# Two layers: selective scan and retention, each with a mixture of experts

A Trainium2 kernel in raw Bass, and a series of changes to it. Each change is traced through the code, then its result is given.

The first layer runs a selective scan over eight blocks of 256 tokens, and each of the four compute engines runs its own `main` of sixteen steps per block. In a step the Tensor engine forms scan inputs in `bank[0:4]`, ScalarE writes decay factors to `abar`, the Vector engine scans into `zb` and multiplies by the C rows in `bank[4]`, and GpSimd adds the two halves, which `y_sum` accumulates in `bank[5]`. During those steps `pro1`, `pro2`, `pro3` and their ScalarE and GpSimd partners prepare the next block, while `finish`, `down` and `down_a` complete the previous one through `yg` and `bank[6]`. Counting semaphores order all of this, several of them seeded by GpSimd at the start so that the first waits pass. Expert routing, a retention layer and a second expert stage over 48 slot tiles follow.

## The inputs

The reference program's inputs, by name, type and shape:

~~~text
L0_attn_X: float32 [8, 256, 128]
L0_attn_ln_g: float32 [128]
L0_attn_ln_b: float32 [128]
L0_attn_W_up1: float32 [256, 128]
L0_attn_conv_w: float32 [256, 1, 4]
L0_attn_conv_b: float32 [256]
L0_attn_W_ll: float32 [288, 256]
L0_attn_b_ll: float32 [288]
L0_attn_A_log: float32 [256, 16]
L0_attn_W_up2: float32 [256, 128]
L0_attn_W_down: float32 [128, 256]
L0_attn_b_down: float32 [128]
L0_ffn_Wr: float32 [128, 8]
L0_ffn_W1: float32 [8, 128, 512]
L0_ffn_b1: float32 [8, 512]
L0_ffn_W2: float32 [8, 512, 128]
L0_ffn_b2: float32 [8, 128]
L1_attn_Wq: float32 [8, 16, 16]
L1_attn_Wk: float32 [8, 16, 16]
L1_attn_Wv: float32 [8, 16, 16]
L1_attn_W1: float32 [128, 128]
L1_attn_W2: float32 [128, 128]
L1_attn_gn_w: float32 [128]
L1_attn_gn_b: float32 [128]
L1_ffn_Wr: float32 [128, 16]
L1_ffn_br: float32 [16]
L1_ffn_W1: float32 [16, 128, 512]
L1_ffn_b1: float32 [16, 512]
L1_ffn_W2: float32 [16, 512, 128]
L1_ffn_b2: float32 [16, 128]
~~~

## The kernel

This version passes the check below. Parts that the changes do not touch are left out, as marked.

~~~python
from contextlib import ExitStack
import concourse.bass as bass
from concourse import mybir
F32 = mybir.dt.float32
BF16 = mybir.dt.bfloat16
I32 = mybir.dt.int32
U32 = mybir.dt.uint32
ALU = mybir.AluOpType
ACT = mybir.ActivationFunctionType
AX = mybir.AxisListType
P = 128
NB, L = 8, 256
T = NB * L
NT = T // P
CH = 512
NC = T // CH
DI, N, K = 256, 16, 4
NH2 = DI // P
LP = L + K
HID = 512
HC = HID // P
E0, KTOP = 8, (T * 2) // 8
E1 = 16
SLOTT = 48
SLOTS = SLOTT * P
YLAG = 6
LAG = 3
HEADS, HD = 8, 16
SC = 384
EPS = 1e-5
PB = HID + P
NBITS = 30
class Chain:
    def __init__(self, eng, sem):
        self.eng, self.sem, self.n, self.calls = eng, sem, 0, 0
    def __call__(self, ins):
        ins.then_inc(self.sem, 1)
        self.n = self.n + 1
        self.calls += 1
        self.eng.wait_ge(self.sem, self.n)
    def loop(self, i, per):
        self.start, self.per, self.calls = self.n, per, 0
        self.n = self.start + i * per
    def end(self, count):
        assert self.calls == self.per, self.calls
        self.n = self.start + count * self.per
def layer_pair(nc, x, cf, mask_d, bits_i, bits_f, cols, conv_t, w_up1, w_up2, w_ll, a_log, a_log_t, w_down,
               wr0, w1_0, w2_0, b2_0, wq, wk, wv, wg, wo, wr1, br1, w1_1, w2_1, b_1, out):
    ctx = ExitStack()
    with ctx:
        def sb(name, shape, dt=F32):
            return ctx.enter_context(nc.sbuf_tensor(name, shape, dt))
        def sem(name):
            return ctx.enter_context(nc.semaphore(name))
        bank = [ctx.enter_context(nc.psum_tensor(f"bank{i}", [P, 512], F32)) for i in range(8)]
# ... lines 56 to 61 left out
        w2b = sb("w2b", [P, 2, HC, P])
        xm = sb("xm", [P, NH2, T])
        gate = sb("gate", [P, NH2, T])
        delta = sb("delta", [P, NH2, T])
        zbuf = sb("zbuf", [P, 4, 2, L])
# ... lines 67 to 71 left out
        xnf = xn[:, :, :].rearrange("p t d -> p (t d)")
        xcur = hb[:, 0:1024].rearrange("p (a h l) -> p a h l", a=2, h=NH2)
        xT = xnf[:, 0:1024].rearrange("p (a c d) -> p a c d", a=2, c=2)
        bcur = sb("bcur", [N, 2, L])
# ... lines 76 to 80 left out
        btok = sb("btok", [P, 2, 2, N])
        mcur = hb[:, 1024:2048].rearrange("p (a h l) -> p a h l", a=2, h=NH2)
        yg = xnf[:, 1024:2048].rearrange("p (a h l) -> p a h l", a=2, h=NH2)
        ident = sb("ident", [P, P])
# ... lines 85 to 92 left out
        NCOL = cols.shape[1]
# ... lines 94 to 153 left out
        xd = nc.dram_tensor("slots_in", [SLOTS, P], F32, kind="Internal").ap()
        yd = nc.dram_tensor("slots_out", [SLOTS, P], F32, kind="Internal").ap()
# ... lines 156 to 174 left out
        S = {n: sem(n) for n in names}
        block = ctx.enter_context(nc.Block())
        FFN = {0: dict(E=E0, e0=0, func=ACT.Gelu, col=C_B10), 1: dict(E=E1, e0=E0, func=ACT.Relu, col=C_B11)}
# ... lines 178 to 193 left out
        def slot_steps(eng, stages):
            def step(t, u):
                for lag, f in stages:
                    k = t - lag
                    if not isinstance(k, int) or 0 <= k < SLOTT:
                        f(k, (u - lag) % 4)
# ... lines 200 to 204 left out
            for t in range(SLOTT, SLOTT + 4):
                step(t, t % 4)
        def later(k, n):
            return not isinstance(k, int) or k >= n
        dve_at = {}
        @block.vector
        def _(dve):
            link = Chain(dve, S["dve_link"])
            V = nc.vector
            def bc(ap, n):
                return ap[:, :, None].broadcast_to([P, NT, n])
# ... lines 216 to 249 left out
            dve_at["inva"] = link.n
            with dve.Fori(0, NC) as j:
                link.loop(j, 5 * NH2)
                for h in range(NH2):
# ... lines 254 to 258 left out
                    link(V.scalar_tensor_tensor(out=hbuf[:, h, 3, :], in0=hbuf[:, h, 3, :], scalar=-1.0, in1=hbuf[:, h, 1, :],
                                                op0=ALU.add, op1=ALU.subtract))
                    link(V.tensor_tensor(d, d, hbuf[:, h, 3, :], ALU.subtract))
                    dve.wait_ge(S["ln_r"], j * 2 + h + 1)
                    link(V.tensor_tensor(d, d, hbuf[:, h, 2, :], ALU.add))
                    dve.sem_inc(S["psd_free"], 1)
                    dve.sem_inc(S["w_r"], 1)
            link.end(NC)
            dve_at["delta"] = link.n
            dve.wait_ge(S["psd_free"], 4 + 4 * NC)
            dve.sem_inc(S["xm_ready"], 1)
            def mult(b, s):
                n2, h = s // 2, s % 2
                dve.wait_ge(S["cbc_ready"], b * 8 + n2 + 1)
                dve.wait_ge(S["ab_free"], b * 16 + (s + 9))
                for r in range(2):
                    n = 2 * n2 + r
                    m = V.scalar_tensor_tensor(out=zb[:, s % 8, r, :], in0=zb[:, s % 8, r, :], scalar=inva[:, h, n:n + 1],
                                               in1=bank[4][:, r * L:(r + 1) * L], op0=ALU.mult, op1=ALU.mult)
                m.then_inc(S["p_ready"], 1)
            def finish(b, par):
                dve.wait_ge(S["m_evac"], b + 1)
                if later(b, 2):
                    dve.wait_ge(S["dn_ready"], b)
                link(V.tensor_tensor(yg[:, par, :, :], xm[:, :, bass.ds(b * L, L)], mcur[:, par, :, :], ALU.mult))
                dve.wait_ge(S["p_free"], b * 16 + (16 + 8))
                yf = yg[:, par, :, :].rearrange("p h l -> p (h l)")
                link(V.tensor_tensor(yf, bank[5][:, :], yf, ALU.subtract))
                dve.sem_inc(S["y_free"], 1)
                V.tensor_tensor(yg[:, par, :, :], yg[:, par, :, :], gate[:, :, bass.ds(b * L, L)], ALU.mult).then_inc(S["yg_ready"], 1)
            def main(b, par):
                for s in range(16):
                    dve.wait_ge(S["ab_ready"], b * 16 + s + 1)
                    dve.wait_ge(S["dw_ready"], b * 16 + s + 1)
                    dve.wait_ge(S["p_free"], b * 16 + s + 1)
                    for r in range(2):
                        m = V.tensor_tensor_scan(zb[:, s % 8, r, :], bank[s % 4][:, r * L:(r + 1) * L], abar[:, s % 8, r, :],
                                                 0.0, ALU.add, ALU.mult)
                    m.then_inc(S["ab_free"], 1)
                    if s >= 1:
                        mult(b, s - 1)
                    elif later(b, 1):
                        mult(b - 1, 15)
                    if s == 4 and later(b, 1):
                        finish(b - 1, 1 - par)
            main(0, 0)
            with dve.Fori(0, 3) as i:
                link.loop(i, 4)
                main(i * 2 + 1, 1)
                main(i * 2 + 2, 0)
            link.end(3)
            main(7, 1)
            mult(7, 15)
            finish(7, 1)
            dve.sem_inc(S["dve_done"], 1)
            for q in range(4):
                dve.wait_ge(S["pe_done"], q + 1)
                t = acc[:, 4 * q:4 * q + 4, :].rearrange("p t d -> p (t d)")
                V.tensor_tensor(t, t, bank[q % 2][:, :], ALU.add).then_inc(S["dve_done"], 1)
            def softmax(E, ready, at, nth):
                s = sc[:, :, 0:E]
                dve.wait_ge(S["pe_done"], ready)
                ps = at[:, 0:NT * E].rearrange("p (t e) -> p t e", t=NT)
                link(V.tensor_reduce(sm[:, 0, :], ps, AX.X, ALU.max))
                link(V.tensor_tensor(s, ps, bc(sm[:, 0, :], E), ALU.subtract))
                dve_at[nth] = link.n
                dve.wait_ge(S["exp_r"], 2 * NC + (1 if E == E0 else 2))
                link(V.tensor_reduce(sm[:, 1, :], s, AX.X, ALU.add))
                link(V.reciprocal(sm[:, 2, :], sm[:, 1, :]))
                link(V.tensor_tensor(s, s, bc(sm[:, 2, :], E), ALU.mult))
            softmax(E0, 5, bank[2], "smax0")
            s0 = sc[:, :, 0:E0]
            def per_e(ap):
                return ap[:, None, :].broadcast_to([P, NT, E0])
            tot = bank[3][:, 0:P].rearrange("p (t e) -> p t e", t=NT)
            link(V.memset(thr[:, :], 0))
            with dve.Fori(0, NBITS) as i:
                link.loop(i, 5)
                link(V.tensor_tensor(cand[:, :], thr[:, :], bis[:, bass.ds(i, 1), :].rearrange("p a e -> p (a e)"), ALU.bitwise_or))
                link(V.tensor_tensor(cmpb[:, :, :], s0, per_e(cand[:, :].bitcast(F32)), ALU.is_ge))
                dve.sem_inc(S["cnt_in"], 1)
                dve.wait_ge(S["cnt_out"], i + 1)
                link(V.tensor_reduce(cnt[:, :], tot.rearrange("p t e -> p e t"), AX.X, ALU.add))
                link(V.scalar_tensor_tensor(out=inc[:, :], in0=cnt[:, :], scalar=float(KTOP),
                                            in1=bfs[:, bass.ds(i, 1), :].rearrange("p a e -> p (a e)"),
                                            op0=ALU.is_ge, op1=ALU.mult))
                link(V.tensor_tensor(thr[:, :], thr[:, :], inc[:, :], ALU.bitwise_or))
# ... lines 346 to 371 left out
            dve.sem_inc(S["dve_done"], 1)
            def bias_rows(first):
                for q in range(4):
                    dve.wait_ge(S["pe_done"], first + q + 1)
                    t = acc[:, 4 * q:4 * q + 4, :].rearrange("p t d -> p (t d)")
                    V.tensor_tensor(t, t, bank[6 + q % 2][:, :], ALU.add).then_inc(S["dve_done"], 1)
# ... lines 378 to 445 left out
            G = NT * HEADS
            g0, g1, g2 = (hbuf[:, 1, k, 0:G] for k in range(3))
            def gb(ap):
                return ap[:, :, None].broadcast_to([P, G, HD])
# ... lines 450 to 473 left out
            def h_out(k, u):
                dve.wait_ge(S["hT_ps"], k + 1)
                if later(k, 2):
                    dve.wait_ge(S["y_ps"], k - 1)
                V.tensor_copy(hT[:, u % 2, :], bank[2 + u % 2][:, :]).then_inc(S["hT_sb"], 1)
            def y_out(k, u):
                dve.wait_ge(S["y_ps"], k + 1)
                if later(k, 4):
                    dve.wait_ge(S[f"y_st{u}"], (k - u) * 4)
                V.tensor_copy(ys[:, u, :], bank[6 + u % 2][:, 0:P]).then_inc(S["y_sb"], 1)
# ... lines 484 to 493 left out
        def _(sp):
            xv = x.rearrange("(t p) d -> p t d", p=P)
            for q in range(4):
                sp.dma_start(acc[:, 4 * q:4 * q + 4, :], xv[:, 4 * q:4 * q + 4, :]).then_inc(S["ld_x"], 16)
            for dst, src in ((ident[:, :], cf[:, 0:P]), (colv[:, :], cols), (cfs[:, :], cf[:, P:P + 401 + SLOTT]),
                             (abar[:, 0:4, :, :].rearrange("p a b l -> p (a b l)"), cf[:, P + 401 + SLOTT:])):
                sp.dma_start(dst, src).then_inc(S["ld_c"], 16)
            for k in range(K):
                sp.dma_start(convb[:, k, :], conv_t[k, :].partition_broadcast(P)).then_inc(S["ld_w"], 16)
            for dst, src in ((wup1, w_up1), (wup2, w_up2),
                             (wll[:, :, :], w_ll.rearrange("(h p) e -> p h e", p=P)),
                             (wdn[:, :, :], w_down.rearrange("(h p) e -> p h e", p=P)),
                             (nega[:, :, :], a_log.rearrange("(h p) n -> p h n", p=P)),
                             (invat[:, :], a_log_t), (wr0s[:, :], wr0), (b2s0[:, :], b2_0),
                             (bis[:, :, :], bits_i), (bfs[:, :, :], bits_f)):
                sp.dma_start(dst, src).then_inc(S["ld_w"], 16)
            with sp.Fori(0, E0 // 2) as i:
                for par in range(2):
                    e = i * 2 + par
                    sp.wait_ge(S["d_ready"], e * NC + 1)
                    sp.dma_start(w1b[:, par, :], w1_0[bass.ds(e, 1), :, :].rearrange("a p h -> p (a h)")).then_inc(S[f"w_ready{par}"], 16)
                    sp.dma_start(w2b[:, par, :, :].rearrange("p c d -> p (c d)"),
                                 w2_0[bass.ds(e, 1), :, :].rearrange("a p h -> p (a h)")).then_inc(S[f"w_ready{par}"], 16)
            sp.wait_ge(S["dve_done"], 7)
            for dst, src in ((maskd, mask_d), (wqs, wq), (wks, wk), (wvs, wv), (wgs, wg), (wos, wo),
                             (wr1s, wr1), (br1s, br1)):
                sp.dma_start(dst, src).then_inc(S["ld_late"], 16)
            for q in range(4):
                e = slice(4 * q, 4 * q + 4)
                sp.dma_start(w1r[:, e, :], w1_1.rearrange("e p h -> p e h")[:, e, :]).then_inc(S["ld_w1"], 16)
                sp.dma_start(w2r[:, e, :, :].rearrange("p e c d -> p e (c d)"),
                             w2_1.rearrange("e p h -> p e h")[:, e, :]).then_inc(S["ld_w1"], 16)
            sp.wait_ge(S["layer0"], 1)
            sp.dma_start(bias1, b_1).then_inc(S["ld_b"], 16)
            sp.wait_ge(S["b_split"], 1)
            sp.wait_ge(S["dve_done"], 17)
            for part, src in enumerate((bhi, bmid, blo)):
                sp.dma_start(b1p[part:part + 1, :, :], src[:, 0:HID]).then_inc(S["ld_bp"], 16)
                sp.dma_start(b2p[part:part + 1, :, :], src[:, HID:PB]).then_inc(S["ld_bp"], 16)
            sp.wait_ge(S["scattered"], 33 * 16)
            def load(k, u):
                if not isinstance(k, int):
                    sp.wait_ge(S["xT_ps"], k - 3)
                sp.dma_start(xs[:, u, :], xd[bass.ds(k * P, P), :]).then_inc(S[f"xs_in{u}"], 16)
            for u in range(4):
                load(u, u)
            with sp.Fori(0, SLOTT // 4 - 1) as i:
                for u in range(4):
                    load(i * 4 + (4 + u), u)
            for q in range(4):
                sp.wait_ge(S["combined"], 4 * q + 4)
                sp.dma_start(out.rearrange("(t p) d -> p t d", p=P)[:, 4 * q:4 * q + 4, :], acc[:, 4 * q:4 * q + 4, :]
                             ).then_inc(S["st_out"], 16)
            sp.wait_ge(S["st_out"], 64)
# ... lines 548 to 550 left out
                def up(k):
                    g = (i * 2 + f["e0"]) * NC + k
                    par = k // NC
                    if k % NC == 0:
                        pe.wait_ge(S[f"w_ready{par}"], i * 32 + (16 * f["e0"] + 32))
                    for c in range(HC):
                        pe.wait_ge(S["h_ready"], g * HC + c + 1)
                        pe.matmul(bank[c][:, :], w1b[:, par, c * P:(c + 1) * P], xnT[:, (k % NC) * CH:(k % NC + 1) * CH],
                                  start=True, stop=True).then_inc(S["u_ready"], 1)
                def down(k):
                    g = (i * 2 + f["e0"]) * NC + k
                    par = k // NC
                    pe.wait_ge(S["h_ready"], g * HC + 2 * HC)
                    pe.wait_ge(S["f_acc"], g + 1)
                    for tt in range(4):
                        for c in range(HC):
                            m = pe.matmul(bank[4 + k % 2][:, tt * P:(tt + 1) * P], hbuf[:, k % 2, c, tt * P:(tt + 1) * P],
                                          w2b[:, par, c, :], start=(c == 0), stop=(c == HC - 1))
                    m.then_inc(S["d_ready"], 1)
# ... lines 570 to 587 left out
        def _(pe):
            pe.wait_ge(S["ld_c"], 64)
            def transpose_norm(ready, free):
                for q in range(4):
                    pe.wait_ge(*ready)
                    if free(q):
                        pe.wait_ge(S["ps_free"], free(q))
                    for r in range(4):
                        m = pe.transpose(bank[q % 2][:, r * P:(r + 1) * P], src(4 * q + r), ident[:, :])
                    m.then_inc(S["ps_ready"], 1)
# ... lines 598 to 605 left out
            with pe.Fori(0, NC) as j:
                for q in range(4):
                    pe.wait_ge(S["psd_free"], j * 4 + q + 1)
                    h = q % 2
                    if q < 2:
# ... lines 611 to 616 left out
                    m.then_inc(S["psd_ready"], 1)
            pe.wait_ge(S["psd_free"], 4 * NC + 4)
            with pe.Fori(0, NC) as j:
                for h in range(NH2):
                    pe.wait_ge(S["psd_free"], j * 2 + (4 * NC + 4 + h - 1))
                    for kh in range(NH2):
                        m = pe.matmul(bank[h][:, :], wll[:, kh, h * P:(h + 1) * P], xm[:, kh, bass.ts(j, CH)],
                                      start=(kh == 0), stop=(kh == NH2 - 1))
                    m.then_inc(S["psd_ready"], 1)
            pe.wait_ge(S["psd_free"], 4 * NC + 4 + 2 * NC)
            DW, CB_, Y, M0, M1 = bank[0:4], bank[4], bank[5], bank[6], bank[7]
            def pro1(b, par):
                pe.wait_ge(S["xcur_ready"], b + 1)
                if not (isinstance(b, int) and b == 0):
                    pe.wait_ge(S["m_evac"], b)
                    pe.wait_ge(S["pro_bte"], b)
                    pe.wait_ge(S["dn_evac"], b - 1) if not (isinstance(b, int) and b == 1) else None
                for c in range(2):
                    for h in range(NH2):
                        pe.transpose(M0[:, c * DI + h * P:c * DI + (h + 1) * P], xcur[:, par, h, c * P:(c + 1) * P], ident[:, :])
                for w in range(2):
                    for h in range(NH2):
                        m = pe.matmul(M1[0:N, w * L:(w + 1) * L], wll[:, h, DI + w * N:DI + (w + 1) * N],
                                      xcur[:, par, h, :], start=(h == 0), stop=(h == NH2 - 1))
                m.then_inc(S["pro_x"], 1)
            def pro2(b, par):
                pe.wait_ge(S["pro_xe"], b + 1)
                pe.sem_inc(S["pe_past"], 1)
                for c in range(2):
                    m = pe.transpose(M0[:, c * N:(c + 1) * N], bcur[:, par, c * P:(c + 1) * P], ident[0:N, 0:N])
                m.then_inc(S["pro_bt"], 1)
            def pro3(b, par):
                pe.wait_ge(S["cb_ready"], b + 1)
                for h in range(NH2):
                    m = pe.matmul(M1[:, h * L:(h + 1) * L], invat[:, h * P:(h + 1) * P], cb[:, par, :], start=True, stop=True)
                m.then_inc(S["m_ready"], 1)
            def down(b, par, last):
                pe.wait_ge(S["yg_ready"], b + 1)
                pe.wait_ge(S["pro_bte"], 8 if last else b + 3)
                for h in range(NH2):
                    m = pe.matmul(M0[:, 0:L], wdn[:, h, :], yg[:, par, h, :], start=(h == 0), stop=(h == NH2 - 1))
                m.then_inc(S["dn_ready"], 1)
            def y_sum(b, s):
                n2, h = s // 2, s % 2
                pe.wait_ge(S["q_ready"], b * 16 + s + 1)
                if s == 0:
                    pe.wait_ge(S["y_free"], b + 1)
                pe.matmul(Y[:, h * L:(h + 1) * L], ident[:, :], zb[:, s % 8, 0, :], start=(s == 0), stop=(s == 15),
                          skip_group_check=True).then_inc(S["p_free"], 1)
            def c_rows(b, par, n2):
                pe.wait_ge(S["p_ready"], b * 16 + 2 * n2 + 2)
                for r in range(2):
                    m = pe.matmul(CB_[:, r * L:(r + 1) * L], selb[:, 2 * n2 + r, :], csp[:, par, :], start=True, stop=True)
                m.then_inc(S["cbc_ready"], 1)
            def main(b, par, more):
                first = isinstance(b, int) and b == 0
                pe.wait_ge(S["csp_lo"], b + 1)
                for s in range(16):
                    n2, h = s // 2, s % 2
                    if h == 0:
                        pe.wait_ge(S["bd_ready"], b * 8 + n2 + 1)
                    pe.wait_ge(S["ab_free"], b * 16 + s + 5)
                    o = DW[s % 4][:, :].rearrange("p (n t) -> p n t", n=2)
                    pe.matmul(o[:, :, 0:P + 1], xT[:, par, 0, h * P:(h + 1) * P], bd[:, par, 0, 2 * n2:2 * n2 + 2, :],
                              start=True, stop=False, skip_group_check=True)
                    pe.matmul(o[:, :, P:L], xT[:, par, 1, h * P:(h + 1) * P], bd[:, par, 1, 2 * n2:2 * n2 + 2, 0:P],
                              start=False, stop=True, skip_group_check=True).then_inc(S["dw_ready"], 1)
                    if h == 1 and s > 1:
                        c_rows(b, par, n2 - 1)
                    elif h == 1 and not first:
                        c_rows(b - 1, 1 - par, 7)
                    if s >= YLAG:
                        y_sum(b, s - YLAG)
                    elif not first:
                        y_sum(b - 1, s + 16 - YLAG)
                    if more:
                        if s == 1:
                            pro1(b + 1, 1 - par)
                        if s == 4:
                            pro2(b + 1, 1 - par)
                        if s == 8:
                            pro3(b + 1, 1 - par)
                    if s == 10 and not first:
                        down(b - 1, 1 - par, not more)
            pe.wait_ge(S["pool_done"], 1)
            pe.wait_ge(S["act_done"], 2)
            pro1(0, 0)
            pro2(0, 0)
            pro3(0, 0)
            main(0, 0, True)
            with pe.Fori(0, 3) as i:
                main(i * 2 + 1, 1, True)
                main(i * 2 + 2, 0, True)
            main(7, 1, False)
            c_rows(7, 1, 7)
            for s in range(16 - YLAG, 16):
                y_sum(7, s)
            pe.wait_ge(S["dn_evac"], 8)
            pe.wait_ge(S["yg_ready"], 8)
            for h in range(NH2):
                m = pe.matmul(M0[:, 0:L], wdn[:, h, :], yg[:, 1, h, :], start=(h == 0), stop=(h == NH2 - 1))
            m.then_inc(S["dn_ready"], 1)
            pe.wait_ge(S["dn_evac"], 9)
            ymt = z2p[:, :, :].rearrange("p b l -> p (b l)")
            for q in range(4):
                pe.wait_ge(S["dve_done"], 3 if q < 2 else 2 + q)
# ... lines 723 to 729 left out
            m.then_inc(S["pe_done"], 1)
            with pe.Fori(0, NBITS + 1) as i:
                pe.wait_ge(S["cnt_in"], i + 1)
                pe.matmul(bank[3][:, 0:P], onesb[:, :], cmpb[:, :, :], start=True, stop=True).then_inc(S["cnt_out"], 1)
# ... lines 734 to 774 left out
            def project(b, par):
                if not (isinstance(b, int) and b == 0):
                    pe.wait_ge(S["qk_sb"], b)
                pe.sem_inc(S["pe_past"], 1)
                for g in range(2):
                    for w, o in ((wqs, 0), (wks, L)):
                        m = pe.matmul(bank[4 + g][:, o:o + L], w[:, g, :], xnT[:, bass.ds(b * L, L)], start=True, stop=True)
                m.then_inc(S["qk_ps"], 1)
            def scores(b, par, h):
                g, hh = h // 4, h % 4
                o = slice(32 * hh, 32 * hh + 32)
                if h == 0:
                    pe.wait_ge(S["qk_sb"], b + 1)
                pe.wait_ge(S["pm_ready"], b * 8 + (h + 1))
                pe.matmul(bank[hh][:, 0:L], qk[o, par, g, 1, 0:P], qk[o, par, g, 0, :], start=True, stop=True)
                pe.matmul(bank[hh][:, L:SC], qk[o, par, g, 1, P:L], qk[o, par, g, 0, P:L], start=True, stop=True
                          ).then_inc(S["s_ready"], 1)
# ... lines 792 to 803 left out
            hh4 = lambda h: h % 4
            def attend(b, par, more):
                for h in range(HEADS):
                    scores(b, par, h)
                    if h >= 3:
                        retain(b, par, h - 3)
                    elif not (isinstance(b, int) and b == 0):
                        retain(b - 1, 1 - par, h + 5)
                    if h == 4 and more:
                        project(b + 1, 1 - par)
# ... lines 814 to 838 left out
            def expert(k):
                return pe.value_load(eidx[0:1, bass.ds(k, 1)], min_val=0, max_val=E1 - 1)
            def turn_x(k, u):
                pe.wait_ge(S[f"xs_in{u}"], (k - u) * 4 + 16)
                if later(k, 2):
                    pe.wait_ge(S["xT_sb"], k - 1)
                pe.transpose(bank[4 + u % 2][:, 0:P], xs[:, u, :], ident[:, :]).then_inc(S["xT_ps"], 1)
# ... lines 846 to 855 left out
            def turn_h(k, u):
                pe.wait_ge(S["h_sb"], k + 1)
                if later(k, 2):
                    pe.wait_ge(S["hT_sb"], k - 1)
                for c in range(HC):
                    m = pe.transpose(bank[2 + u % 2][:, c * P:(c + 1) * P], hs[:, u % 2, c * P:(c + 1) * P], ident[:, :])
                m.then_inc(S["hT_ps"], 1)
            def down(k, u):
                e = expert(k)
                if later(k, 2):
                    pe.wait_ge(S["y_sb"], k - 1)
                pe.sem_inc(S["pe_past"], 1)
                pe.matmul(bank[6 + u % 2][:, 0:P], onesb[0:3, :], b2p[:, bass.ds(e, 1), :], start=True, stop=False)
                pe.wait_ge(S["hT_sb"], k + 1)
                pe.sem_inc(S["pe_past"], 1)
                for c in range(HC):
                    m = pe.matmul(bank[6 + u % 2][:, 0:P], hT[:, u % 2, c * P:(c + 1) * P], w2r[:, bass.ds(e, 1), c, :],
                                  start=False, stop=(c == HC - 1))
                m.then_inc(S["y_ps"], 1)
            slot_steps(pe, ((0, turn_x), (1, up), (2, turn_h), (LAG, down)))
        @block.scalar
        def _(act):
# ... lines 878 to 889 left out
            def norm_sqrt(k):
                act.wait_ge(S["dve_link"], dve_at[k])
                nc.scalar.activation(st[:, 3, :], st[:, 2, :], ACT.Sqrt).then_inc(S["abs_r"], 1)
            norm_sqrt(0)
            norm_sqrt(1)
            with act.Fori(0, NC) as j:
                for q in range(4):
                    h = q % 2
                    act.wait_ge(S["psd_ready"], j * 4 + q + 1)
                    act.sem_inc(S["act_past"], 1)
                    if q < 2:
                        nc.scalar.activation(xm[:, h, bass.ts(j, CH)], bank[q][:, :], ACT.Silu,
                                             bias=colv[:, C_CB + h:C_CB + h + 1]).then_inc(S["psd_free"], 1)
                    else:
                        nc.scalar.activation(gate[:, h, bass.ts(j, CH)], bank[q][:, :], ACT.Silu).then_inc(S["psd_free"], 1)
            sp_t = hbuf
            with act.Fori(0, NC) as j:
                for h in range(NH2):
                    act.wait_ge(S["psd_ready"], j * 2 + (4 * NC + h + 1))
# ... lines 909 to 911 left out
                    act.wait_ge(S["abs_r"], j * 2 + (2 + h + 1))
                    nc.scalar.activation(sp_t[:, h, 1, :], sp_t[:, h, 0, :], ACT.Exp, scale=-1.0).then_inc(S["exp_r"], 1)
                    act.wait_ge(S["exp_r"], j * 2 + h + 1)
                    nc.scalar.activation(sp_t[:, h, 2, :], sp_t[:, h, 1, :], ACT.Ln, bias=1.0).then_inc(S["ln_r"], 1)
            def pro_a(b, par):
                act.wait_ge(S["pro_x"], b + 1)
                if not (isinstance(b, int) and b < 2):
                    act.wait_ge(S["dw_ready"], b * 16 - 16)
                    act.wait_ge(S["cb_ready"], b - 1)
                    act.wait_ge(S["cbc_ready"], b * 8 - 8)
                nc.scalar.activation(xT[:, par, :, :].rearrange("p c d -> p (c d)"), bank[6][:, :], ACT.Copy).then_inc(S["ee"], 1)
                nc.scalar.activation(bcur[:, par, :], bank[7][0:N, 0:L], ACT.Identity, bias=colv[0:N, C_BB:C_BB + 1]
                                     ).then_inc(S["ee"], 1)
                nc.scalar.activation(ccur[:, par, :], bank[7][0:N, L:2 * L], ACT.Identity, bias=colv[0:N, C_BC:C_BC + 1]
                                     ).then_inc(S["ee"], 1)
                act.wait_ge(S["ee"], b * 3 + 3)
                nc.scalar.activation(csp[0:N, par, :], ccur[:, par, :], ACT.Copy).then_inc(S["pro_xe"], 1)
                act.wait_ge(S["pro_xe"], b + 1)
                act.sem_inc(S["csp_hi"], 1)
            def pro_b(b, par):
                act.wait_ge(S["pro_bt"], b + 1)
                if not (isinstance(b, int) and b < 2):
                    act.wait_ge(S["bd_ready"], b * 8 - 8)
                nc.scalar.activation(btok[:, par, :, :].rearrange("p c n -> p (c n)"), bank[6][:, 0:2 * N], ACT.Copy
# ... lines 936 to 939 left out
                nc.scalar.activation(csp[64:64 + N, par, :], cres[:, 1, :], ACT.Copy).then_inc(S["csp_lo"], 1)
            def pro_c(b, par):
                act.wait_ge(S["m_ready"], b + 1)
                if not (isinstance(b, int) and b < 2):
                    act.wait_ge(S["yg_ready"], b - 1)
                nc.scalar.activation(mcur[:, par, :, :].rearrange("p h l -> p (h l)"), bank[7][:, :], ACT.Copy
                                     ).then_inc(S["m_evac"], 1)
            ymt = z2p[:, :, :].rearrange("p b l -> p (b l)")
            def down_a(b, par):
                act.wait_ge(S["dn_ready"], b + 2)
                act.sem_inc(S["act_past"], 1)
                nc.scalar.activation(ymt[:, bass.ds(b * L, L)], bank[6][:, 0:L], ACT.Identity,
                                     bias=colv[:, C_DN:C_DN + 1]).then_inc(S["dn_evac"], 1)
            def main(b, par, more):
                for s in range(16):
                    n2, h = s // 2, s % 2
                    act.wait_ge(S["ab_free"], b * 16 + s + 1)
                    act.sem_inc(S["act_past"], 1)
                    for r in range(2):
                        n = 2 * n2 + r
                        m = nc.scalar.activation(abar[:, s % 8, r, :], delta[:, h, bass.ds(b * L, L)], ACT.Exp,
                                                 scale=negs[:, h, n:n + 1])
                    m.then_inc(S["ab_ready"], 1)
                    if s == 13 and not (isinstance(b, int) and b == 0):
                        down_a(b - 1, 1 - par)
                    if more:
                        if s == 4:
                            pro_a(b + 1, 1 - par)
                        if s == 9:
                            pro_b(b + 1, 1 - par)
                        if s == 12:
                            pro_c(b + 1, 1 - par)
            negs = nega
# ... lines 973 to 977 left out
            act.wait_ge(S["dve_link"], dve_at["delta"])
            main(0, 0, True)
            with act.Fori(0, 3) as i:
                main(i * 2 + 1, 1, True)
                main(i * 2 + 2, 0, True)
            main(7, 1, False)
            down_a(7, 1)
            act.wait_ge(S["dve_link"], dve_at["smax0"])
            nc.scalar.activation(sc[:, :, 0:E0], sc[:, :, 0:E0], ACT.Exp).then_inc(S["exp_r"], 1)
            def gate_rows(E, first):
                for q in range(4):
                    act.wait_ge(S["pe_done"], first + q + 1)
                    nc.scalar.activation(gtT[0:E, 4 * q:4 * q + 4, :].rearrange("e t p -> e (t p)"), bank[6][0:E, :], ACT.Copy
                                         ).then_inc(S["act_done"], 1)
# ... lines 992 to 1000 left out
            def qk_out(b, par):
                act.wait_ge(S["qk_ps"], b + 1)
                if not (isinstance(b, int) and b < 2):
                    act.wait_ge(S["pm_free"], b * 8)
                for g in range(2):
                    m = nc.scalar.activation(qk[:, par, g, :, :].rearrange("p w l -> p (w l)"), bank[4 + g][:, :], ACT.Copy)
                m.then_inc(S["qk_sb"], 1)
            def ret_out(b, par):
                act.wait_ge(S["pm_free"], b * 8 + 16)
                act.sem_inc(S["act_past"], 1)
                nc.scalar.activation(ret[:, bass.ds(b * 2, 2), :], bank[6 + par][:, 0:2 * P].rearrange("p (t d) -> p t d", t=2),
                                     ACT.Copy).then_inc(S["r_free"], 1)
            qk_out(0, 0)
            qk_out(1, 1)
            with act.Fori(0, 3) as i:
                ret_out(i * 2, 0)
                qk_out(i * 2 + 2, 0)
# ... lines 1018 to 1026 left out
            def x_out(k, u):
                act.wait_ge(S["xT_ps"], k + 1)
                if later(k, 2):
                    act.wait_ge(S["h_ps"], k - 1)
                nc.scalar.activation(xsT[:, u % 2, :], bank[4 + u % 2][:, 0:P], ACT.Copy).then_inc(S["xT_sb"], 1)
            def relu(k, u):
                act.wait_ge(S["h_ps"], k + 1)
                if later(k, 2):
                    act.wait_ge(S["hT_ps"], k - 1)
                nc.scalar.activation(hs[:, u % 2, :], bank[u % 2][:, :], ACT.Relu).then_inc(S["h_sb"], 1)
            def store(k, u):
                act.wait_ge(S["y_sb"], k + 1)
                act.dma_start(yd[bass.ds(k * P, P), :], ys[:, u, :]).then_inc(S[f"y_st{u}"], 16)
            slot_steps(act, ((0, x_out), (1, relu), (4, store)))
        @block.gpsimd
        def _(pool):
            link = Chain(pool, S["pool_link"])
            for name, n in (("psd_free", 4), ("ab_free", 8), ("p_ready", 2), ("y_free", 1), ("p_free", 8), ("dn_evac", 1), ("dn_ready", 1),
                            ("h_ready", HC), ("d_ready", 5), ("pm_free", 8), ("f_acc", 2), ("w_r", 2), ("pm_ready", 4),
                            ("r_free", 2)):
                pool.sem_inc(S[name], n)
            link(nc.gpsimd.memset(z2p[:, :, 0:K - 1], 0.0))
            link(nc.gpsimd.memset(csp[:, :, :], 0.0))
            link(nc.gpsimd.memset(bd[:, 0, 0, 0, 0:P], 0.0))
            nc.gpsimd.dma_start(xd.rearrange("(p k) d -> p k d", p=P), bd[:, 0, 0, 0, None, 0:P].broadcast_to([P, SLOTT, P])
                                ).then_inc(S["scattered"], 16)
            pool.wait_ge(S["ld_w"], 14 * 16)
            for k in range(K):
                m = nc.gpsimd.tensor_tensor(wconv[:, k, :], wup1, convb[:, k, :], ALU.mult)
            m.then_inc(S["wconv_ready"], 1)
            pool.wait_ge(S["dve_link"], dve_at["inva"])
            pool.sem_inc(S["pool_done"], 1)
            pool.wait_ge(S["xm_ready"], 1)
            pool.wait_ge(S["scattered"], 16)
            def pro_x(b, par):
                if not (isinstance(b, int) and b < 2):
                    pool.wait_ge(S["pro_x"], b - 1)
                pool.sem_inc(S["pool_past"], 1)
                nc.gpsimd.tensor_copy(xcur[:, par, :, :], xm[:, :, bass.ds(b * L, L)]).then_inc(S["xcur_ready"], 1)
            def pro_c(b, par):
                pool.wait_ge(S["csp_hi"], b + 1)
                if not (isinstance(b, int) and b == 0):
                    pool.wait_ge(S["csp_lo"], b)
                nc.gpsimd.tensor_tensor(cres[:, 0, :], ccur[:, par, :], csp[0:N, par, :], ALU.subtract).then_inc(S["csp_r"], 1)
                if not (isinstance(b, int) and b == 0):
                    pool.wait_ge(S["m_ready"], b)
                nc.gpsimd.tensor_tensor(cb[:, par, :], ccur[:, par, :], bcur[:, par, :], ALU.mult).then_inc(S["cb_ready"], 1)
            def pro_m(b, par):
                pool.wait_ge(S["csp_mid"], b + 1)
                pool.sem_inc(S["pool_past"], 1)
                nc.gpsimd.tensor_copy(cmid[:, :], cres[:, 0, :]).then_inc(S["pool_link"], 1)
                pool.wait_ge(S["pool_link"], b + link.n + 1)
                nc.gpsimd.tensor_tensor(cres[:, 1, :], cres[:, 0, :], cmid[:, :], ALU.subtract).then_inc(S["csp_r2"], 1)
            def pro_bd(b, par, n2):
                if n2 == 0:
                    pool.wait_ge(S["pro_bte"], b + 1)
                    if not (isinstance(b, int) and b < 2):
                        pool.wait_ge(S["dw_ready"], b * 16 - 16)
                n = slice(2 * n2, 2 * n2 + 2)
                for c in range(2):
                    m = nc.gpsimd.tensor_tensor(bd[:, par, c, n, :], bid[:, None, :].broadcast_to([P, 2, P + 1]),
                                                btok[:, par, c, n, None].broadcast_to([P, 2, P + 1]), ALU.mult)
                m.then_inc(S["bd_ready"], 1)
            def main(b, par, more):
                for s in range(16):
                    pool.wait_ge(S["p_ready"], b * 16 + s + 3)
                    nc.gpsimd.tensor_tensor(zb[:, s % 8, 0, :], zb[:, s % 8, 0, :], zb[:, s % 8, 1, :], ALU.add
                                            ).then_inc(S["q_ready"], 1)
                    if more:
                        if s == 3:
                            pro_c(b + 1, 1 - par)
                        if s == 5:
                            pro_m(b + 1, 1 - par)
                        if s == 8 and not (isinstance(b, int) and b == 6):
                            pro_x(b + 2, par)
                        if s >= 7 and s % 2:
                            pro_bd(b + 1, 1 - par, (s - 7) // 2)
                    if s in (1, 3, 5):
                        pro_bd(b, par, 5 + s // 2)
            pro_x(0, 0)
            pro_x(1, 1)
            pro_c(0, 0)
            pro_m(0, 0)
            for n2 in range(5):
                pro_bd(0, 0, n2)
            main(0, 0, True)
            with pool.Fori(0, 2) as i:
                main(i * 2 + 1, 1, True)
                main(i * 2 + 2, 0, True)
            main(5, 1, True)
            main(6, 0, True)
            main(7, 1, False)
            pool.wait_ge(S["ld_b"], 16)
            pool.wait_ge(S["dve_done"], 16)
            link.n = link.n + NB
            link(nc.gpsimd.tensor_copy(bhi, bias1))
            link(nc.gpsimd.tensor_tensor(bres, bias1, bhi, ALU.subtract))
            link(nc.gpsimd.tensor_copy(bmid, bres))
            link(nc.gpsimd.tensor_tensor(bres, bres, bmid, ALU.subtract))
            link(nc.gpsimd.tensor_copy(blo, bres))
            pool.sem_inc(S["b_split"], 1)
            pool.wait_ge(S["scattered"], 16)
            for t in range(NT):
                for w in range(2):
# ... lines 1131 to 1133 left out
            for u in range(4):
                pool.wait_ge(S[f"y_st{u}"], SLOTT // 4 * 16)
            for t in range(NT):
                for w in range(2):
# ... lines 1138 to 1141 left out
def kernel(**inputs):
    import numpy as np
    import concourse.bacc as bacc
    from concourse.bass_utils import run_bass_kernel_spmd as run
    a = {k: np.asarray(v) for k, v in inputs.items()}
    f = np.float32
# ... lines 1148 to 1155 left out
    cf = np.concatenate([ident, bid, np.ones((P, P), f), np.triu(np.ones((P, P), f), 1),
                         np.tile(np.arange(E1, dtype=f), (P, 1)),
                         np.tile(np.arange(SLOTT, dtype=f), (P, 1)), sel.reshape(P, -1)], axis=1)
# ... lines 1159 to 1162 left out
    bits = np.tile((1 << np.arange(NBITS - 1, -1, -1))[None, :, None], (P, 1, E0))
# ... lines 1164 to 1176 left out
    def padded(w):
        o = np.zeros((P, 2, 4, 32), f)
        for h in range(HEADS):
            o[h * HD:(h + 1) * HD, h // 4, h % 4, 0:HD] = w[h]
        return o.reshape(P, 2, P)
# ... lines 1182 to 1196 left out
    ins = {k: nc.dram_tensor(f"in_{k}", v.shape, mybir.dt.from_np(v.dtype), kind="ExternalInput").ap()
           for k, v in arrays.items()}
    out = nc.dram_tensor("out_x", [T, P], F32, kind="ExternalOutput").ap()
# ... lines 1200 to 1203 left out
~~~

## The check

Each version is built for the chip and then run in the instruction-level simulator with its race detector on. The run must end, and the outputs must be finite and agree with the reference within bounds. A version can fail by a data race (a PSUM bank conflict among them), a semaphore race, a deadlock, NaN or inf, wrong values, a read of memory that it has not written, or a refusal by the build. The simulator fills memory that was never written with NaN and refuses most reads of bytes that still belong to an earlier tile.

## Change 1, to the kernel above

~~~diff
--- before.py
+++ after.py
@@ -308,8 +308,7 @@
                 main(i * 2 + 2, 0)
             link.end(3)
             main(7, 1)
-            mult(7, 15)
-            finish(7, 1)
+            dve.wait_ge(S["p_free"], 8 * 16 + 8)
             dve.sem_inc(S["dve_done"], 1)
             for q in range(4):
                 dve.wait_ge(S["pe_done"], q + 1)
~~~

The change removes the `mult(7, 15)` and `finish(7, 1)` calls after the last `main` on the Vector engine and puts a wait for `p_free` to reach `8 * 16 + 8` in their place. Two things are to be checked: whether `p_ready` reaches every count that leads to the last `y_sum` and its `p_free` increment, and whether `yg_ready` reaches 8 for the final `wdn` matmul.

`p_ready` starts at 2 and each `mult` adds one. In the Vector engine's `main`, steps 1 to 15 call `mult(b, s - 1)`, and step 0 calls `mult(b - 1, 15)` only under `later(b, 1)`. Eight blocks give 8 * 15 = 120 calls and blocks 1 to 7 give seven more, so the count ends at 2 + 127 = 129. GpSimd in `main(7, 1, False)` at step 15 waits for 7 * 16 + 15 + 3 = 130. Its addition never runs and `q_ready` stays at 127. `y_sum(7, 15)` wants 128, so `p_free` stays at 8 + 127 = 135, while the new wait wants 136. No call left in the program supplies the missing `p_ready`.

`yg_ready` rises once per `finish`. The calls left are those for blocks 0 to 6, made in blocks 1 to 7, so it ends at 7, and `pe.wait_ge(S["yg_ready"], 8)` could not pass either. The Tensor engine reaches that line only after its loop of `y_sum(7, s)`, so it stops first at `y_sum(7, 15)`, and the kernel never ends.

Verdict: it deadlocks.

Result: the version deadlocked.

~~~text
DeadlockException: Deadlock detected!
simulate(): machine quiescent with 10 timeline(s) still parked — deadlock:
  The program has branches, so an instruction said to be still to come may never run.
  Core 0: PL is stuck at I-6148 (TensorTensor, kernel.py:1092): p_ready (Sem124) is 129 and must be >= 130. Everything found on this core that adds to it has run; DVE I-979 (TensorScalarPtr, kernel.py:276) is the last in program order.
  Core 0: PE is stuck at I-2748 (Matmult, kernel.py:663): q_ready (Sem125) is 127 and must be >= 128. PL I-6148 (TensorTensor, kernel.py:1092) would add 1, but PL is stuck at it.
  Core 0: DVE is stuck at I-981 (EventSemaphore, just before kernel.py:316): p_free (Sem126) is 135 and must be >= 136. PE I-2748 (Matmult, kernel.py:663) would add 1, but PE is stuck at it.
[cut]
~~~

## Change 2, to the kernel above

~~~diff
--- before.py
+++ after.py
@@ -946,7 +946,7 @@
                                      ).then_inc(S["m_evac"], 1)
             ymt = z2p[:, :, :].rearrange("p b l -> p (b l)")
             def down_a(b, par):
-                act.wait_ge(S["dn_ready"], b + 2)
+                act.wait_ge(S["dn_ready"], b + 1)
                 act.sem_inc(S["act_past"], 1)
                 nc.scalar.activation(ymt[:, bass.ds(b * L, L)], bank[6][:, 0:L], ACT.Identity,
                                      bias=colv[:, C_DN:C_DN + 1]).then_inc(S["dn_evac"], 1)
@@ -960,7 +960,7 @@
                         m = nc.scalar.activation(abar[:, s % 8, r, :], delta[:, h, bass.ds(b * L, L)], ACT.Exp,
                                                  scale=negs[:, h, n:n + 1])
                     m.then_inc(S["ab_ready"], 1)
-                    if s == 13 and not (isinstance(b, int) and b == 0):
+                    if s == 10 and not (isinstance(b, int) and b == 0):
                         down_a(b - 1, 1 - par)
                     if more:
                         if s == 4:
~~~

The change lowers the `dn_ready` count that `down_a` waits for from `b + 2` to `b + 1` and calls `down_a` at step 10 instead of step 13. Two things are to be checked: whether `dn_ready` at `b + 1`, with its seed, implies that `down(b)` has written `bank[6]`, and whether every wait before `down` can be met with `down_a` at step 10.

`dn_ready` is seeded with 1, and each `down` adds one on its last matmul. A count of `b + 1` therefore covers `down(0)` to `down(b - 1)` only. `down_a(0)`, called in ScalarE's `main` for block 1, waits for 1, which the seed alone meets. It reads `bank[6][:, 0:L]`, which `down(0)` writes as `M0` in step 10 of the Tensor engine's block 1. ScalarE's other waits do not help: `ab_free` at 27 is the seed 8 plus 19 scans, so scan inputs through step 2, and `pro_b` at step 9 waited for `pro_bt` 3, from `pro2` in step 4. Both precede `down(0)` in the Tensor engine's program, and so does `c_rows` of step 7, the latest that GpSimd's `pro_m` in step 5 can rest on through `mult(1, 5)`.

`down(0)` waits for `yg_ready` 1, from `finish(0)` in Vector step 4, and for `pro_bte` 3, the count that `pro_bd` takes as the mark that block 2's `btok` is filled. `pro_b` fills it in ScalarE step 9, before step 10, so nothing blocks.

The read and the matmuls on bank 6, all 128 partitions, stay unordered. The Trainium skill's page "PSUM — Partial Sum Buffer" says the hardware does not arbitrate such a pair.

Verdict: it fails with a data race.

Result: the version failed with a data race.

~~~text
PsumBankConflict: PSUM bank conflict (core 0): Activation READ(bank6) and the earlier PE WRITE(bank6) both use PSUM bank 6, partitions 0-31, and nothing orders them: the earlier instruction is PE instruction #225 and engine Activation is only synchronized with PE instructions through #209. Two engines may not access one 2048-byte PSUM bank within the same 32-partition quadrant at the same time, reads included and whether or not their bytes overlap (here partitions 0-127 on PE and 0-127 on Activation): the bank is one single-ported RAM per partition and the hardware does not arbitrate. On trn2 the NEFF runs to completion and NRT reports TRAINIUM_NC_ERROR_TYPE_PSUM_COLLISION (NRT_EXEC_COMPLETED_WITH_ERR, code 1004), a colliding read can return corrupted data and a colliding Activation or DVE write is mostly dropped; measured for every pairing of a PE write, an Activation read or write and a DVE read or write in one block, clean across quadrants and across banks. Order the two with a semaphore wait, or put them on different banks. (neuron-cc's scheduler fences such pairs, in a pass concourse does not run; Tile serializes the accesses to each PSUM bank.)
[cut]
~~~

## Change 3, to the kernel above

~~~diff
--- before.py
+++ after.py
@@ -23,7 +23,6 @@
 E1 = 16
 SLOTT = 48
 SLOTS = SLOTT * P
-YLAG = 6
 LAG = 3
 HEADS, HD = 8, 16
 SC = 384
@@ -681,14 +680,14 @@
                               start=True, stop=False, skip_group_check=True)
                     pe.matmul(o[:, :, P:L], xT[:, par, 1, h * P:(h + 1) * P], bd[:, par, 1, 2 * n2:2 * n2 + 2, 0:P],
                               start=False, stop=True, skip_group_check=True).then_inc(S["dw_ready"], 1)
-                    if h == 1 and s > 1:
+                    if h == 0 and s:
                         c_rows(b, par, n2 - 1)
-                    elif h == 1 and not first:
+                    elif h == 0 and not first:
                         c_rows(b - 1, 1 - par, 7)
-                    if s >= YLAG:
-                        y_sum(b, s - YLAG)
+                    if s >= 4:
+                        y_sum(b, s - 4)
                     elif not first:
-                        y_sum(b - 1, s + 16 - YLAG)
+                        y_sum(b - 1, s + 12)
                     if more:
                         if s == 1:
                             pro1(b + 1, 1 - par)
@@ -709,7 +708,7 @@
                 main(i * 2 + 2, 0, True)
             main(7, 1, False)
             c_rows(7, 1, 7)
-            for s in range(16 - YLAG, 16):
+            for s in range(12, 16):
                 y_sum(7, s)
             pe.wait_ge(S["dn_evac"], 8)
             pe.wait_ge(S["yg_ready"], 8)
@@ -946,7 +945,7 @@
                                      ).then_inc(S["m_evac"], 1)
             ymt = z2p[:, :, :].rearrange("p b l -> p (b l)")
             def down_a(b, par):
-                act.wait_ge(S["dn_ready"], b + 2)
+                act.wait_ge(S["dn_ready"], b + 1)
                 act.sem_inc(S["act_past"], 1)
                 nc.scalar.activation(ymt[:, bass.ds(b * L, L)], bank[6][:, 0:L], ACT.Identity,
                                      bias=colv[:, C_DN:C_DN + 1]).then_inc(S["dn_evac"], 1)
@@ -1041,7 +1040,7 @@
         @block.gpsimd
         def _(pool):
             link = Chain(pool, S["pool_link"])
-            for name, n in (("psd_free", 4), ("ab_free", 8), ("p_ready", 2), ("y_free", 1), ("p_free", 8), ("dn_evac", 1), ("dn_ready", 1),
+            for name, n in (("psd_free", 4), ("ab_free", 8), ("p_ready", 2), ("y_free", 1), ("p_free", 8), ("dn_evac", 1),
                             ("h_ready", HC), ("d_ready", 5), ("pm_free", 8), ("f_acc", 2), ("w_r", 2), ("pm_ready", 4),
                             ("r_free", 2)):
                 pool.sem_inc(S[name], n)
@@ -1088,6 +1087,8 @@
                                                 btok[:, par, c, n, None].broadcast_to([P, 2, P + 1]), ALU.mult)
                 m.then_inc(S["bd_ready"], 1)
             def main(b, par, more):
+                if more:
+                    pro_x(b + 1, 1 - par)
                 for s in range(16):
                     pool.wait_ge(S["p_ready"], b * 16 + s + 3)
                     nc.gpsimd.tensor_tensor(zb[:, s % 8, 0, :], zb[:, s % 8, 0, :], zb[:, s % 8, 1, :], ALU.add
@@ -1097,24 +1098,19 @@
                             pro_c(b + 1, 1 - par)
                         if s == 5:
                             pro_m(b + 1, 1 - par)
-                        if s == 8 and not (isinstance(b, int) and b == 6):
-                            pro_x(b + 2, par)
                         if s >= 7 and s % 2:
                             pro_bd(b + 1, 1 - par, (s - 7) // 2)
                     if s in (1, 3, 5):
                         pro_bd(b, par, 5 + s // 2)
             pro_x(0, 0)
-            pro_x(1, 1)
             pro_c(0, 0)
             pro_m(0, 0)
             for n2 in range(5):
                 pro_bd(0, 0, n2)
             main(0, 0, True)
-            with pool.Fori(0, 2) as i:
+            with pool.Fori(0, 3) as i:
                 main(i * 2 + 1, 1, True)
                 main(i * 2 + 2, 0, True)
-            main(5, 1, True)
-            main(6, 0, True)
             main(7, 1, False)
             pool.wait_ge(S["ld_b"], 16)
             pool.wait_ge(S["dve_done"], 16)
~~~

The change issues `c_rows` at even steps, shortens the `y_sum` lag to four, drops the `dn_ready` seed with a lower `down_a` count, and calls `pro_x` one block ahead. Two things are to be checked: whether every `dn_ready` wait matches the unseeded count, and whether GpSimd can reach `pro_x(b + 1, 1 - par)` while the Tensor engine waits for `xcur_ready` in `pro1` at step 1.

The printed waits on `dn_ready` are in `down_a` and `finish`. Unseeded, a count of `b + 1` ends with `down(b)`, the writer that `down_a(b)` needs; seven calls inside `main` and the final matmul pair make the 8 that `down_a(7, 1)` wants. `finish(b)` still waits for `b`, so for `down(b - 1)`, issued in step 10 of the Tensor engine's block `b`. For blocks 0 to 6 the scan before `finish(b)` already needed an input from block `b + 1`, and `finish(7, 1)` waits for `down(6)`, whose own waits `finish(6)` and the last `pro_b` meet.

`pro1(4)` in step 1 of block 3 waits for `xcur_ready` 5. GpSimd leaves block 2 once `p_ready` is 50, that is after `mult(2, 15)` in Vector step 0 of block 3. That needs `dw_ready` 49 and `cbc_ready` 24. Step 0 of the Tensor engine now issues both, ahead of `pro1`. `pro_x(4, 0)` then waits for `pro_x` 3, so `pro1(2)` has read that half.

The shorter lag holds too: `y_sum(b, 0)` follows the input and `c_rows` of step 4, and `y_sum(b - 1, 15)` ran in step 3, so `finish(b - 1)` in Vector step 4 can raise `y_free`.

Verdict: it passes the check.

Result: the version passed the check.

## Change 4, on top of change 3

~~~diff
--- before.py
+++ after.py
@@ -278,7 +278,7 @@
             def finish(b, par):
                 dve.wait_ge(S["m_evac"], b + 1)
                 if later(b, 2):
-                    dve.wait_ge(S["dn_ready"], b)
+                    dve.wait_ge(S["dn_ready"], b - 1)
                 link(V.tensor_tensor(yg[:, par, :, :], xm[:, :, bass.ds(b * L, L)], mcur[:, par, :, :], ALU.mult))
                 dve.wait_ge(S["p_free"], b * 16 + (16 + 8))
                 yf = yg[:, par, :, :].rearrange("p h l -> p (h l)")
@@ -298,7 +298,7 @@
                         mult(b, s - 1)
                     elif later(b, 1):
                         mult(b - 1, 15)
-                    if s == 4 and later(b, 1):
+                    if s == 6 and later(b, 1):
                         finish(b - 1, 1 - par)
             main(0, 0)
             with dve.Fori(0, 3) as i:
~~~

The change lowers `finish`'s `dn_ready` count from `b` to `b - 1` and calls `finish` at step 6 instead of step 4. Two things are to be checked: whether `dn_ready` at `b - 1` implies that `down(b - 2)` has finished reading `yg`, and whether the Vector engine can reach `finish` at step 6 while `y_sum(b, 0)` at step 4 waits for `y_free`.

`yg` has two halves, so `finish(b)` overwrites what `down(b - 2)` read. `dn_ready` has no seed in the version it starts from, and each `down` raises it on its last matmul. A count of `b - 1` therefore covers `down(0)` to `down(b - 2)`, and the half is free when `finish(b)` writes it.

`y_sum(b, 0)` stands in step 4 of the Tensor engine's `main` and waits for `y_free` at `b + 1`. The seed is 1 and each `finish` adds one, so in block 1 it wants 2, which only `finish(0)` can give. `finish(0)` now stands in step 6 of the Vector engine's block 1. Before it, step 5 waits for `dw_ready` at 16 + 5 + 1 = 22.

The Tensor engine has issued sixteen inputs in block 0 and steps 0 to 4 of block 1, so `dw_ready` is 21. The next one is in its step 5, behind `y_sum(1, 0)`. The Vector engine waits for step 5's input, the Tensor engine waits for `y_free`, and `finish(0)` lies one step beyond the Vector engine's wait. Neither can move.

Verdict: it deadlocks.

Result: the version deadlocked.

~~~text
DeadlockException: Deadlock detected!
simulate(): machine quiescent with 10 timeline(s) still parked — deadlock:
  Core 0: DVE waits for PE, PE waits for DVE.
  The program has branches, so an instruction said to be still to come may never run.
  Core 0: DVE is stuck at I-432 (EventSemaphore, just before kernel.py:294): dw_ready (Sem122) is 21 and must be >= 22. PE I-2232 (Matmult, kernel.py:681) adds 1 on each pass of its loop, and PE is stuck in that loop at I-2308; 47 more instructions would add to it.
  Core 0: PE is stuck at I-2308 (Matmult, kernel.py:663): y_free (Sem128) is 1 and must be >= 2. DVE I-477 (EventSemaphore, just before kernel.py:287) would add 1, but comes 21 instructions after I-432, where DVE is stuck; 3 more instructions would add to it.
[cut]
~~~

## Change 5, to the kernel above

~~~diff
--- before.py
+++ after.py
@@ -1088,6 +1088,8 @@
                                                 btok[:, par, c, n, None].broadcast_to([P, 2, P + 1]), ALU.mult)
                 m.then_inc(S["bd_ready"], 1)
             def main(b, par, more):
+                if more:
+                    pro_x(b + 1, 1 - par)
                 for s in range(16):
                     pool.wait_ge(S["p_ready"], b * 16 + s + 3)
                     nc.gpsimd.tensor_tensor(zb[:, s % 8, 0, :], zb[:, s % 8, 0, :], zb[:, s % 8, 1, :], ALU.add
@@ -1097,24 +1099,17 @@
                             pro_c(b + 1, 1 - par)
                         if s == 5:
                             pro_m(b + 1, 1 - par)
-                        if s == 8 and not (isinstance(b, int) and b == 6):
-                            pro_x(b + 2, par)
-                        if s >= 7 and s % 2:
-                            pro_bd(b + 1, 1 - par, (s - 7) // 2)
-                    if s in (1, 3, 5):
-                        pro_bd(b, par, 5 + s // 2)
+                        if s >= 8:
+                            pro_bd(b + 1, 1 - par, s - 8)
             pro_x(0, 0)
-            pro_x(1, 1)
             pro_c(0, 0)
             pro_m(0, 0)
-            for n2 in range(5):
+            for n2 in range(8):
                 pro_bd(0, 0, n2)
             main(0, 0, True)
-            with pool.Fori(0, 2) as i:
+            with pool.Fori(0, 3) as i:
                 main(i * 2 + 1, 1, True)
                 main(i * 2 + 2, 0, True)
-            main(5, 1, True)
-            main(6, 0, True)
             main(7, 1, False)
             pool.wait_ge(S["ld_b"], 16)
             pool.wait_ge(S["dve_done"], 16)
~~~

The change calls `pro_x` for the next block at the start of GpSimd's `main` and issues all eight `pro_bd` calls in steps 8 to 15. Two things are to be checked: whether `bd_ready` reaches each count the Tensor engine's `main` awaits without a cycle through `p_ready`, and whether `xcur_ready` can reach the count that `pro1` awaits at step 1.

Each `pro_bd` call adds one to `bd_ready`. Eight precede block 0, and GpSimd's block `b` makes eight for block `b + 1`, with `n2` equal to `s - 8`. The Tensor engine asks for number `n2` in step `2 * n2` of block `b + 1`. Numbers 0 to 5 follow additions up to step 13, whose last `cbc_ready` comes from `c_rows` in step 15 of block `b`. Numbers 6 and 7 follow `mult(b, 14)` and `mult(b, 15)`. These need `c_rows(b, par, 7)` from step 1 of block `b + 1`, and the latter also that block's first input from step 0. They are awaited in steps 12 and 14, so no circle forms.

`pro1(4)` in step 1 of block 3 waits for `xcur_ready` 5. GpSimd enters block 3 once `p_ready` is 50, after `mult(2, 15)`, which needs `dw_ready` 49 and `cbc_ready` 24. Step 0 issues the first, and in step 1 the `elif h == 1 and not first:` branch issues the second above `pro1`. Between them `y_sum(2, 11)` needs only GpSimd's step 11 of block 2. `pro_x(4, 0)` waits for `pro_x` 3, so `pro1(2)` has read that half.

Verdict: it passes the check.

Result: the version passed the check.

## Change 6, on top of change 3

~~~diff
--- before.py
+++ after.py
@@ -23,6 +23,7 @@
 E1 = 16
 SLOTT = 48
 SLOTS = SLOTT * P
+YLAG = 6
 LAG = 3
 HEADS, HD = 8, 16
 SC = 384
@@ -275,18 +276,9 @@
                     m = V.scalar_tensor_tensor(out=zb[:, s % 8, r, :], in0=zb[:, s % 8, r, :], scalar=inva[:, h, n:n + 1],
                                                in1=bank[4][:, r * L:(r + 1) * L], op0=ALU.mult, op1=ALU.mult)
                 m.then_inc(S["p_ready"], 1)
-            def finish(b, par):
-                dve.wait_ge(S["m_evac"], b + 1)
-                if later(b, 2):
-                    dve.wait_ge(S["dn_ready"], b)
-                link(V.tensor_tensor(yg[:, par, :, :], xm[:, :, bass.ds(b * L, L)], mcur[:, par, :, :], ALU.mult))
-                dve.wait_ge(S["p_free"], b * 16 + (16 + 8))
-                yf = yg[:, par, :, :].rearrange("p h l -> p (h l)")
-                link(V.tensor_tensor(yf, bank[5][:, :], yf, ALU.subtract))
-                dve.sem_inc(S["y_free"], 1)
-                V.tensor_tensor(yg[:, par, :, :], yg[:, par, :, :], gate[:, :, bass.ds(b * L, L)], ALU.mult).then_inc(S["yg_ready"], 1)
             def main(b, par):
                 for s in range(16):
+                    h = s % 2
                     dve.wait_ge(S["ab_ready"], b * 16 + s + 1)
                     dve.wait_ge(S["dw_ready"], b * 16 + s + 1)
                     dve.wait_ge(S["p_free"], b * 16 + s + 1)
@@ -296,10 +288,16 @@
                     m.then_inc(S["ab_free"], 1)
                     if s >= 1:
                         mult(b, s - 1)
-                    elif later(b, 1):
-                        mult(b - 1, 15)
-                    if s == 4 and later(b, 1):
-                        finish(b - 1, 1 - par)
+                mult(b, 15)
+                dve.wait_ge(S["m_evac"], b + 1)
+                if not (isinstance(b, int) and b < 2):
+                    dve.wait_ge(S["dn_ready"], b - 1)
+                link(V.tensor_tensor(yg[:, par, :, :], xcur[:, par, :, :], mcur[:, par, :, :], ALU.mult))
+                dve.wait_ge(S["p_free"], b * 16 + (16 + 8))
+                yf = yg[:, par, :, :].rearrange("p h l -> p (h l)")
+                link(V.tensor_tensor(yf, bank[5][:, :], yf, ALU.subtract))
+                dve.sem_inc(S["y_free"], 1)
+                V.tensor_tensor(yg[:, par, :, :], yg[:, par, :, :], gate[:, :, bass.ds(b * L, L)], ALU.mult).then_inc(S["yg_ready"], 1)
             main(0, 0)
             with dve.Fori(0, 3) as i:
                 link.loop(i, 4)
@@ -307,8 +305,7 @@
                 main(i * 2 + 2, 0)
             link.end(3)
             main(7, 1)
-            mult(7, 15)
-            finish(7, 1)
+            dve.wait_ge(S["p_free"], 8 * 16 + 8)
             dve.sem_inc(S["dve_done"], 1)
             for q in range(4):
                 dve.wait_ge(S["pe_done"], q + 1)
@@ -681,13 +678,9 @@
                     pe.matmul(o[:, :, P:L], xT[:, par, 1, h * P:(h + 1) * P], bd[:, par, 1, 2 * n2:2 * n2 + 2, 0:P],
                               start=False, stop=True, skip_group_check=True).then_inc(S["dw_ready"], 1)
                     if h == 0 and s:
-                        c_rows(b, par, n2 - 1)
-                    elif h == 0 and not first:
-                        c_rows(b - 1, 1 - par, 7)
+                        c_rows(b, par, s // 2 - 1)
                     if s >= 4:
                         y_sum(b, s - 4)
-                    elif not first:
-                        y_sum(b - 1, s + 12)
                     if more:
                         if s == 1:
                             pro1(b + 1, 1 - par)
@@ -695,8 +688,13 @@
                             pro2(b + 1, 1 - par)
                         if s == 8:
                             pro3(b + 1, 1 - par)
-                    if s == 10 and not first:
+                    if s == 6 and not first:
                         down(b - 1, 1 - par, not more)
+                c_rows(b, par, 7)
+                y_sum(b, 12)
+                y_sum(b, 13)
+                y_sum(b, 14)
+                y_sum(b, 15)
             pe.wait_ge(S["pool_done"], 1)
             pe.wait_ge(S["act_done"], 2)
             pro1(0, 0)
@@ -707,9 +705,6 @@
                 main(i * 2 + 1, 1, True)
                 main(i * 2 + 2, 0, True)
             main(7, 1, False)
-            c_rows(7, 1, 7)
-            for s in range(12, 16):
-                y_sum(7, s)
             pe.wait_ge(S["dn_evac"], 8)
             pe.wait_ge(S["yg_ready"], 8)
             for h in range(NH2):
@@ -917,7 +912,6 @@
                 if not (isinstance(b, int) and b < 2):
                     act.wait_ge(S["dw_ready"], b * 16 - 16)
                     act.wait_ge(S["cb_ready"], b - 1)
-                    act.wait_ge(S["cbc_ready"], b * 8 - 8)
                 nc.scalar.activation(xT[:, par, :, :].rearrange("p c d -> p (c d)"), bank[6][:, :], ACT.Copy).then_inc(S["ee"], 1)
                 nc.scalar.activation(bcur[:, par, :], bank[7][0:N, 0:L], ACT.Identity, bias=colv[0:N, C_BB:C_BB + 1]
                                      ).then_inc(S["ee"], 1)
@@ -959,7 +953,7 @@
                         m = nc.scalar.activation(abar[:, s % 8, r, :], delta[:, h, bass.ds(b * L, L)], ACT.Exp,
                                                  scale=negs[:, h, n:n + 1])
                     m.then_inc(S["ab_ready"], 1)
-                    if s == 13 and not (isinstance(b, int) and b == 0):
+                    if s == 10 and not (isinstance(b, int) and b == 0):
                         down_a(b - 1, 1 - par)
                     if more:
                         if s == 4:
@@ -1059,6 +1053,7 @@
             pool.wait_ge(S["scattered"], 16)
             def pro_x(b, par):
                 if not (isinstance(b, int) and b < 2):
+                    pool.wait_ge(S["yg_ready"], b - 1)
                     pool.wait_ge(S["pro_x"], b - 1)
                 pool.sem_inc(S["pool_past"], 1)
                 nc.gpsimd.tensor_copy(xcur[:, par, :, :], xm[:, :, bass.ds(b * L, L)]).then_inc(S["xcur_ready"], 1)
@@ -1098,14 +1093,12 @@
                             pro_c(b + 1, 1 - par)
                         if s == 5:
                             pro_m(b + 1, 1 - par)
-                        if s >= 7 and s % 2:
-                            pro_bd(b + 1, 1 - par, (s - 7) // 2)
-                    if s in (1, 3, 5):
-                        pro_bd(b, par, 5 + s // 2)
+                        if s >= 8:
+                            pro_bd(b + 1, 1 - par, s - 8)
             pro_x(0, 0)
             pro_c(0, 0)
             pro_m(0, 0)
-            for n2 in range(5):
+            for n2 in range(8):
                 pro_bd(0, 0, n2)
             main(0, 0, True)
             with pool.Fori(0, 3) as i:
~~~

The change finishes each block inside its own `main` on the Vector and Tensor engines, reads `xcur` for `yg`, moves `down`, `down_a` and `pro_bd`, and drops `pro_a`'s `cbc_ready` wait. Two things are to be checked: whether `pro_x` overwrites `xcur` only after its last reader without a cycle through `yg_ready`, and whether `pro_a` writes `csp` only after `c_rows` has read it.

`pro_x(b + 1, 1 - par)` overwrites the `xcur` half that block `b - 1` used, read by `pro1(b - 1)` and now by the Vector engine's `yg` product. GpSimd waits for `pro_x` at `b` and `yg_ready` at `b`; the latter's last increment follows that product in Vector `main(b - 1)`, after `link` has waited for it. It needs `p_free` at `b * 16 + 8`, so `y_sum(b - 1, 15)` at the end of the Tensor engine's block `b - 1`. That needs GpSimd's step 15 addition and `c_rows(b - 1, 1 - par, 7)`, all inside block `b - 1`. Nothing in the chain needs `pro_x(b + 1, 1 - par)`.

`pro_a(b + 1, 1 - par)` rewrites the `csp` half that `c_rows` last read at the end of block `b - 1`. It first waits for `pro_x` at `b + 2`, raised by the last matmul of `pro1(b + 1, 1 - par)` in step 1 of block `b`. The Trainium skill's page "TensorE: Matmul & The Clock Gate" says matmuls complete in program order, so this wait covers those reads.

`down(b - 1)` in step 6 needs `pro_b` from ScalarE step 9, ahead of `down_a` in step 10.

Verdict: it passes the check.

Result: the version passed the check.
